# A change to a kernel

A Trainium2 kernel in raw Bass. Each change is traced through the code before it is run; then its result is given, and at the end why.

## The inputs

The reference program's inputs, by name, type and shape:

~~~text
x: float32 [6250, 256]
src: int32 [206250]
dst: int32 [206250]
edge_weight1: float32 [206250, 1]
L0_gnn_W1: float32 [256, 256]
L0_gnn_b1: float32 [256]
L0_gnn_W2: float32 [256, 256]
L0_gnn_b2: float32 [256]
L0_ffn_router_w: float32 [8, 256]
L0_ffn_w1: float32 [8, 256, 256]
L0_ffn_b1: float32 [8, 256]
L0_ffn_w2: float32 [8, 256, 256]
L0_ffn_b2: float32 [8, 256]
~~~

## The kernel

This version passes the check below. Parts that the changes do not touch are left out, as marked.

~~~python
import concourse.bass as bass
from concourse import mybir
from contextlib import ExitStack
F32 = mybir.dt.float32
F16 = mybir.dt.float16
I32 = mybir.dt.int32
ALU = mybir.AluOpType
ACT = mybir.ActivationFunctionType
AX = mybir.AxisListType.X
P = 128
D = 256
HALF = D // P
N_NODES = 6250
N_EDGES = 206250
EXPERTS = 8
TILES = -(-N_NODES // P)
# ... lines 17 to 20 left out
GROUPS_PER_STEP = 3
STEPS = TILES
CHUNKS_PER_STEP = GROUP * GROUPS_PER_STEP
CHUNKS = STEPS * CHUNKS_PER_STEP
GROUPS = STEPS * GROUPS_PER_STEP
CHUNKS_PAD = CHUNKS + GROUP
# ... lines 27 to 31 left out
BATCH = 7
# ... lines 33 to 37 left out
PARTS = GROUPS // PART
# ... lines 39 to 47 left out
def gnn_ffn_kernel(nc, x, src, dst, weight, gnn_w1, gnn_b1, gnn_w2, gnn_b2,
                   router, moe_w1, moe_b1, moe_w2, moe_b2, out):
    ctx = ExitStack()
    with ctx:
# ... lines 52 to 54 left out
        def sem(name):
            if name not in semaphores:
                semaphores[name] = ctx.enter_context(nc.semaphore(name))
            return semaphores[name]
# ... lines 59 to 66 left out
        w_edge = sb("w_edge", [P, CHUNKS_PAD])
        idx = sb("idx", [P, 2, GROUPS_PER_STEP, GROUP], I32)
        base_f = sb("base_f", [P, GROUPS + 1])
        base_i = sb("base_i", [P, GROUPS + 1], I32)
# ... lines 71 to 77 left out
        router_sb = sb("router_sb", [P, HALF, EXPERTS])
        moe_w1_sb = sb("moe_w1_sb", [P, EXPERTS, HALF, D])
        moe_w2_sb = sb("moe_w2_sb", [P, EXPERTS, HALF, D])
        moe_b1_sb = sb("moe_b1_sb", [P, EXPERTS * HALF])
        moe_b2_sb = sb("moe_b2_sb", [EXPERTS, D])
# ... lines 83 to 94 left out
        extent = tmp("extent", [P, 2, GROUPS + 1])
        extent_all = tmp("extent_all", [P, 2, GROUPS + 1])
        span = tmp("span", [P, GROUPS + 1])
        span_max = tmp("span_max", [P, 1])
        span_i = tmp("span_i", [P, 1], I32)
        slack = tmp("slack", [P, GROUPS + 1])
        slack_min = tmp("slack_min", [P, 1])
        tile_due = tmp("tile_due", [P, GROUPS + 3])
        zeros = tmp("zeros", [P, P], F16)
        iota_lo = tmp("iota_lo", [P, LO], F16)
        iota_hi = tmp("iota_hi", [P, HI], F16)
        deg_root = tmp("deg_root", [P, TILES])
        stats = tmp("stats", [P, TILES, 6])
        mean = tmp("mean", [P, TILES])
        var = tmp("var", [P, TILES])
# ... lines 110 to 115 stand in the diff
        s_extent = sem("extent_ready")
        s_extent_all = sem("extent_reduced")
        s_var = sem("variance_ready")
        s_std = sem("deviation_ready")
# ... lines 120 to 126 stand in the diff
                chain[0] += 1
                ins.then_inc(s_chain_v, 1)
            dve.wait_ge(s_chain_v, chain[0])
        with nc.Block() as block:
            @block.sync
            def _(sp):
                sp.dma_start(dst_i[:], dst).then_inc(s_edge, 16)
# ... lines 134 to 140 stand in the diff
            def _(act):
                act.dma_start(w1_sb[:], gnn_w1.rearrange("(k p) n -> p k n", p=P)).then_inc(s_wt, 16)
                act.dma_start(b1_sb[:], gnn_b1.partition_broadcast(P)).then_inc(s_wt, 16)
                act.dma_start(w2_sb[:], gnn_w2.rearrange("(k p) n -> p k n", p=P)).then_inc(s_wt, 16)
                act.dma_start(b2_sb[:], gnn_b2.partition_broadcast(P)).then_inc(s_wt, 16)
                act.dma_start(router_sb[:], router.rearrange("(k p) n -> p k n", p=P)).then_inc(s_moe, 16)
                act.dma_start(moe_b1_sb[:], moe_b1).then_inc(s_moe, 16)
                act.dma_start(moe_b2_sb[:], moe_b2).then_inc(s_moe, 16)
            @block.gpsimd
            def _(pool):
                def iota_of(out, pattern, base=0, per_partition=0):
                    nc.gpsimd.iota(out, pattern=pattern, base=base, channel_multiplier=per_partition,
                                   allow_small_or_imprecise_dtypes=True).then_inc(s_const, 1)
                iota_of(tile_due[:], [[P, STEPS + 1], [0, GROUPS_PER_STEP]], base=-P)
# ... lines 155 to 168 left out
            def _(dve):
# ... lines 170 to 176 left out
                dve_steps(dve,
                          nc.vector.tensor_tensor(span[:], extent_all[:, 0, :], extent_all[:, 1, :], ALU.add),
                          nc.vector.tensor_scalar(base_f[:], extent_all[:, 0, :], -1.0, None, ALU.mult))
                dve_steps(dve,
                          nc.vector.tensor_reduce(span_max[:], span[:, 0:GROUPS], AX, ALU.max),
                          nc.vector.tensor_copy(base_i[:], base_f[:]),
                          nc.vector.tensor_tensor(slack[:], base_f[:], tile_due[:, 1:GROUPS + 2], ALU.subtract))
                dve_steps(dve,
                          nc.vector.tensor_copy(span_i[:], span_max[:]),
                          nc.vector.tensor_reduce(slack_min[:], slack[:, 0:GROUPS], AX, ALU.min))
# ... lines 187 to 191 left out
                dve_steps(dve,
                          nc.vector.tensor_scalar(choice_i[:, 0:1], span_i[:], 1.0, None, ALU.add),
                          nc.vector.tensor_tensor(choice_i[:, 1:2], slack_min[:], span_max[:], ALU.mult))
        def norm_factors_dve(dve):
            dve.wait_ge(s_x, PASSES * 16)
            with dve.Fori(0, PASSES) as it:
# ... lines 198 to 203 left out
            nc.vector.tensor_tensor(mean[:], mean_even, mean_odd, ALU.add).then_inc(s_factor, 1)
            nc.vector.tensor_tensor(gap[:], mean_even, mean_odd, ALU.subtract).then_inc(s_factor, 1)
            nc.vector.tensor_tensor(var[:], squares_even, squares_odd, ALU.add).then_inc(s_factor, 1)
# ... lines 207 to 211 left out
            nc.vector.scalar_tensor_tensor(var[:], gap[:], 0.25, var[:], ALU.mult, ALU.add).then_inc(s_var, 1)
# ... lines 213 to 233 left out
        def degrees_of_windows(temporary):
# ... lines 235 to 240 left out
            base_hi_i = tmp_("base_high_i", [P, GROUPS + 1], I32)
            base_hi = tmp_("base_high", [P, GROUPS + 1], F32)
            low_hot = tmp_("low_hot", [P, PARTS_PER_PASS, PART * GROUP, LOW], F16)
            high_hot = tmp_("high_hot", [P, PARTS_PER_PASS, PART * GROUP, HIGHS], F16)
            blocks = tmp_("count_blocks", [LOWS, GROUPS, BLOCK], F16)
# ... lines 246 to 250 left out
            sets = [(0, P), (P, GROUPS)]
# ... lines 252 to 263 left out
            with nc.Block() as block:
# ... lines 265 to 272 left out
                def _(dve):
# ... lines 274 to 282 left out
                    nc.vector.tensor_tensor(hi_h[:].rearrange("p (g c) -> p g c", c=GROUP),
                                            digit_i[:].rearrange("p (g c) -> p g c", c=GROUP),
                                            bc(base_hi[:].unsqueeze(2), [P, GROUPS + 1, GROUP]),
# ... lines 286 to 290 left out
                    with dve.Fori(0, PARTS // PARTS_PER_PASS) as it:
# ... lines 292 to 300 left out
                    nc.vector.tensor_tensor(dst_rel[:].rearrange("p (g c) -> p g c", c=GROUP),
                                            dst_f[:].rearrange("p (g c) -> p g c", c=GROUP),
                                            bc(base_f[:].unsqueeze(2), [P, GROUPS + 1, GROUP]), ALU.subtract)
# ... lines 304 to 317 left out
                def _(act):
                    with act.Fori(0, PARTS // PARTS_PER_PASS) as it:
# ... lines 320 to 337 left out
                def _(pe):
# ... lines 339 to 344 left out
                    with pe.Fori(0, PARTS // PARTS_PER_PASS) as it:
# ... lines 346 to 379 left out
        def degrees_of_edges(temporary):
# ... lines 381 to 385 left out
            onehot_lo = tmp_("onehot_lo", [P, GROUPS_PER_STEP, GROUP, LO], F16)
            onehot_hi = tmp_("onehot_hi", [P, GROUPS_PER_STEP, GROUP, HI], F16)
# ... lines 388 to 395 left out
            with nc.Block() as block:
# ... lines 397 to 412 left out
                def _(dve):
# ... lines 414 to 422 left out
                    with dve.Fori(0, STEPS) as it:
                        for j in range(GROUPS_PER_STEP):
                            dve.wait_ge(s_used, it * GROUPS_PER_STEP + j + 1)
# ... lines 426 to 437 left out
                def _(pe):
                    pe.sem_inc(s_used, GROUPS_PER_STEP)
                    nc.tensor.matmul(bank[3][0:LO, 0:HI], zeros[:, 0:LO], zeros[:, 0:HI], start=True, stop=False)
                    with pe.Fori(0, STEPS) as it:
                        for j in range(GROUPS_PER_STEP):
                            pe.wait_ge(s_hot, (it * GROUPS_PER_STEP + j) * 2 + 2)
# ... lines 444 to 459 left out
        place = sb("place", [P, GROUPS_PER_STEP, GROUP, WINDOW])
# ... lines 461 to 463 left out
        comb_t = sb("comb_t", [EXPERTS, P])
        def write_first_table():
# ... lines 466 to 472 left out
            with nc.Block() as block:
                @block.sync
                def _(sp):
                    with sp.Fori(0, PASSES) as it:
                        tiles = bass.ds(it * BATCH, BATCH)
                        sp.wait_ge(s_g, it * BATCH + (BATCH + 2))
                        sp.dma_start(table_1_tiles[:, tiles, :], rows[:, tiles, :]).then_inc(s_store, 16)
# ... lines 480 to 484 left out
                def _(act):
# ... lines 486 to 488 left out
                    with act.Fori(0, PASSES) as it:
# ... lines 490 to 497 left out
                def _(pe):
# ... lines 499 to 508 left out
                    pe.sem_inc(s_g, 2)
                    with pe.Fori(0, PASSES) as it:
                        transpose(it * BATCH, 0)
                        for j in range(BATCH):
                            t = it * BATCH + j
                            if j + 1 < BATCH:
                                transpose(t + 1, j + 1)
                            pe.wait_ge(s_xt, t + 3)
                            pe.wait_ge(s_g, t + (1 if j else 2))
                            for k in range(HALF):
                                last = nc.tensor.matmul(bank[3 + j % 2][:, 0:D], buf_b[:, j, k * P:(k + 1) * P],
                                                        w1_sb[:, k, :], start=(k == 0), stop=(k == HALF - 1))
# ... lines 521 to 526 stand in the diff
                            dve.wait_ge(s_h, t + 1)
                            nc.vector.scalar_tensor_tensor(row(t), b1_sb[:], dinv[:, bass.ds(t, 1)],
                                                           bank[3 + j % 2][:, 0:D], ALU.mult, ALU.add)\
                                .then_inc(s_g, 1)
        def windows(tag):
            s_window = sem(f"windows_{tag}")
            def make(dve):
                nc.vector.tensor_copy(base_i[:], base_f[:]).then_inc(s_window, 1)
                nc.vector.tensor_tensor(dst_rel[:].rearrange("p (g c) -> p g c", c=GROUP),
                                        dst_f[:].rearrange("p (g c) -> p g c", c=GROUP),
                                        bc(base_f[:].unsqueeze(2), [P, GROUPS + 1, GROUP]),
                                        ALU.subtract).then_inc(s_window, 1)
                dve.wait_ge(s_window, 2)
            return make
        def edge_sums(tag, table, layer):
            s_idx = [sem(f"indices_{tag}{j}") for j in range(GROUPS_PER_STEP)]
            s_row = [sem(f"rows_gathered_{tag}{j}") for j in range(GROUPS_PER_STEP)]
            s_last = [sem(f"last_rows_gathered_{tag}{j}") for j in range(GROUPS_PER_STEP)]
# ... lines 545 to 551 left out
            def sp_indices(sp, it, j, n):
                sp.wait_ge(s_sum, n + 1)
                sp.dma_start(idx[:, layer, j, :], src[:, bass.ds(it * CHUNKS_PER_STEP + j * GROUP, GROUP)])\
                    .then_inc(s_idx[j], 16)
# ... lines 556 to 564 left out
            def dve_place(dve, it, j, n):
                c = it * CHUNKS_PER_STEP + j * GROUP
                slot = place[:, j % GROUPS_PER_STEP]
# ... lines 568 to 572 left out
                nc.vector.tensor_tensor(slot, slot, bc(w_edge[:, bass.ds(c, GROUP)].unsqueeze(2),
                                                       [P, GROUP, WINDOW]), ALU.mult).then_inc(s_place, 1)
            def dve_add(dve, it, j, n):
                first = dve.value_load(base_i[0:1, bass.ds(it * GROUPS_PER_STEP + j, 1)], min_val=0, max_val=NODES)
# ... lines 577 to 579 left out
                nc.vector.tensor_tensor(window, window, bank[1][:, 0:HALF * WINDOW]
                                        .rearrange("p (k n) -> p k n", k=HALF), ALU.add).then_inc(s_add, 1)
            def act_copy(act, n):
                act.wait_ge(s_sum, n + 1 + GROUPS_PER_STEP)
                nc.scalar.activation(sum_rows[:], bank[0][0:WINDOW, 0:D], ACT.Copy).then_inc(s_copy, 1)
# ... lines 585 to 601 left out
            def wait_added(eng, n):
                eng.wait_ge(s_add, n + 2)
            parts = Parts()
            parts.sp_indices = sp_indices
# ... lines 606 to 609 left out
            parts.act_copy = act_copy
# ... lines 611 to 613 left out
            parts.s_add = s_add
            parts.s_row = s_row
            parts.s_last = s_last
            parts.s_sum = s_sum
            parts.s_turn = s_turn
            return parts
        def sum_edges_in_rounds(tag, table, layer, rounds):
            make_windows = windows(tag)
            e = edge_sums(tag, table, layer)
            s_next = sem(f"next_round_{tag}")
            with nc.Block() as block:
                @block.vector
                def _(dve):
                    make_windows(dve)
                    dve.sem_inc(e.s_add, 1)
                @block.tensor
                def _(pe):
                    pe.sem_inc(e.s_sum, GROUPS_PER_STEP)
            with nc.Fori(0, rounds) as rnd:
                with nc.Block() as block:
                    def steps(eng):
                        with eng.Fori(0, STEPS) as it:
                            for j in range(GROUPS_PER_STEP):
                                step = rnd * STEPS + it
                                yield it, j, step, step * GROUPS_PER_STEP + j
                    @block.sync
                    def _(sp):
                        for it, j, step, n in steps(sp):
                            e.sp_indices(sp, it, j, n)
                    @block.gpsimd
                    def _(pool):
                        for it, j, step, n in steps(pool):
                            e.pool_gather(pool, j, step)
                    @block.vector
                    def _(dve):
                        for it, j, step, n in steps(dve):
                            e.dve_place(dve, it, j, n)
                            e.dve_add(dve, it, j, n)
                        nc.vector.tensor_scalar(base_i[:], base_i[:], float(WINDOW), float(NODES), ALU.add,
                                                ALU.min).then_inc(s_next, 1)
                        nc.vector.tensor_scalar(dst_rel[:], dst_rel[:], -float(WINDOW), None, ALU.add)\
# ... lines 655 to 658 left out
                    def _(act):
                        for it, j, step, n in steps(act):
                            e.act_copy(act, n)
                    @block.tensor
                    def _(pe):
                        for it, j, step, n in steps(pe):
                            e.pe_sum(pe, it, j, n)
                            e.pe_transpose(pe, n)
                with nc.Block() as block:
                    @block.gpsimd
                    def _(pool):
                        pool.dma_reset()
                        for j in range(GROUPS_PER_STEP):
                            pool.sem_clear(e.s_row[j])
                            pool.sem_clear(e.s_last[j])
        def second_table():
            relu_t, biased, table_row, own_row, summed = [buf_a[:, i, :] for i in range(5)]
# ... lines 676 to 696 left out
            def dve_own(dve, m):
                dve.wait_ge(s_own_t, m + 1)
                nc.vector.tensor_tensor(summed.rearrange("p (k n) -> p k n", k=HALF),
                                        bank[4][:, 0:D].rearrange("p (k n) -> p k n", k=HALF),
                                        agg[:, :, bass.ds(m * P, P)], ALU.add).then_inc(s_summed, 1)
            def act_relu(act, m):
                act.wait_ge(s_summed, m + 1)
                nc.scalar.activation(relu_t, summed, ACT.Relu).then_inc(s_relu, 1)
# ... lines 705 to 710 left out
            def dve_bias(dve, m):
                dve.wait_ge(s_u, m + 1)
                nc.vector.scalar_tensor_tensor(biased, bank[2][:, 0:D], dinv[:, bass.ds(m, 1)], b2_sb[:],
                                               ALU.mult, ALU.add).then_inc(s_v, 1)
# ... lines 715 to 739 left out
            parts.act_relu = act_relu
# ... lines 741 to 748 left out
        def expert_tiles():
# ... lines 750 to 752 left out
            logits_p, comb_t_p, bias_p = bank[3][:, 0:EXPERTS], bank[3][0:EXPERTS, P:2 * P], bank[3][:, D:2 * D]
# ... lines 754 to 784 left out
            def chain_restart(dve):
                dve.sem_clear(s_chain)
                chain[0] = 0
# ... lines 788 to 791 left out
            def credits(pe):
                pe.wait_ge(s_moe, 16 * EXPERT_WEIGHTS)
# ... lines 794 to 796 left out
            def sp_load(sp, m, first=False):
                if not first:
                    sp.wait_ge(s_x1, m)
                sp.dma_start(x_in, x[bass.ds(m * P, P), :]).then_inc(s_x, 16)
            def act_relu(act, m, first=False):
                if not first:
                    act.wait_ge(s_rows, m)
                nc.scalar.activation(relu_t.rearrange("p (k n) -> p k n", k=HALF),
                                     agg[:, :, bass.ds(m * P, P)], ACT.Relu).then_inc(s_relu, 1)
            def pe_rows(pe, m):
                pe.wait_ge(s_relu, m + 1)
                for k in range(HALF):
                    last = nc.tensor.transpose(rows_p[:, k * P:(k + 1) * P], relu_t[:, k * P:(k + 1) * P], ident[:])
                last.then_inc(s_rows, 1)
            def dve_residual(dve, m):
                dve.wait_ge(s_rows, m + 1)
                dve.wait_ge(s_x, m * 16 + 16)
                nc.vector.scalar_tensor_tensor(x1, rows_p, dinv[:, bass.ds(m, 1)], x_in, ALU.mult,
                                               ALU.add).then_inc(s_x1, 1)
                dve.wait_ge(s_x1, m + 1)
                step(dve, nc.vector.bn_stats(mstat, x1))
                nc.vector.bn_aggr(mv, mstat).then_inc(s_var, 1)
            def act_std(act, m):
                act.wait_ge(s_var, m + 1)
                nc.scalar.activation(inv_std, mv[:, 1:2], ACT.Sqrt, bias=eps[:, 0:1]).then_inc(s_std, 1)
            def dve_normalise(dve, m, first=False):
                dve.wait_ge(s_std, m + 1)
                step(dve, nc.vector.reciprocal(inv_std, inv_std))
                step(dve, nc.vector.scalar_tensor_tensor(neg_mean, mv[:, 0:1], -1.0, inv_std, ALU.mult, ALU.mult))
                if not first:
                    dve.wait_ge(s_yt, m)
                nc.vector.tensor_scalar(y, x1, inv_std, neg_mean, ALU.mult, ALU.add).then_inc(s_y, 1)
                dve.wait_ge(s_y, m + 1)
                step(dve, nc.vector.tensor_tensor(x1_y, x1, y, ALU.add))
            def pe_y(pe, m, first=False):
                pe.wait_ge(s_y, m + 1)
                if not first:
                    pe.wait_ge(s_yt_sb, m)
                for k in range(HALF):
                    last = nc.tensor.transpose(y_t_p[:, k * P:(k + 1) * P], y[:, k * P:(k + 1) * P], ident[:])
                last.then_inc(s_yt, 1)
            def act_y_t(act, t):
                act.wait_ge(s_yt, t + 1)
                act.wait_ge(s_hid, t * EXPERTS + 1)
                nc.scalar.activation(y_t, y_t_p, ACT.Copy).then_inc(s_yt_sb, 1)
            def pe_logits(pe, t):
                pe.wait_ge(s_yt_sb, t + 1)
                for k in range(HALF):
                    last = nc.tensor.matmul(logits_p, y_t[:, k * P:(k + 1) * P], router_sb[:, k, :],
                                            start=(k == 0), stop=(k == 1))
                last.then_inc(s_logit, 1)
            def dve_logit_max(dve, t):
                dve.wait_ge(s_logit, t + 1)
                nc.vector.tensor_reduce(neg_max, logits_p, AX, ALU.max, negate=True).then_inc(s_nmax, 1)
            def act_exp(act, t):
                act.wait_ge(s_nmax, t + 1)
                nc.scalar.activation(prob, logits_p, ACT.Exp, bias=neg_max, accum_out=exp_sum).then_inc(s_exp, 1)
            def dve_combine(dve, t):
                dve.wait_ge(s_exp, t + 1)
                step(dve, nc.vector.reciprocal(exp_inv, exp_sum))
                step(dve, nc.vector.tensor_scalar(prob, prob, exp_inv, None, ALU.mult))
                step(dve, nc.vector.max(top_p, prob))
                step(dve, nc.vector.max_index(top_u[:], top_p, prob))
                step(dve, nc.vector.tensor_copy(top_i, top_u[:]))
                step(dve, nc.vector.tensor_tensor(pair_sum, top_p[:, 0:1], top_p[:, 1:2], ALU.add))
                step(dve, nc.vector.tensor_scalar(pair_sum, pair_sum, 1e-12, None, ALU.max))
                step(dve, nc.vector.reciprocal(pair_inv, pair_sum))
                step(dve, nc.vector.tensor_scalar(top_w, top_p[:, 0:2], pair_inv, None, ALU.mult))
                step(dve, nc.vector.tensor_scalar(comb_0, iota[:, 0:EXPERTS], top_i[:, 0:1], top_w[:, 0:1],
                                                  ALU.is_equal, ALU.mult))
                step(dve, nc.vector.tensor_scalar(comb_1, iota[:, 0:EXPERTS], top_i[:, 1:2], top_w[:, 1:2],
                                                  ALU.is_equal, ALU.mult))
                nc.vector.tensor_tensor(comb, comb_0, comb_1, ALU.add).then_inc(s_comb, 1)
            def pe_combine_t(pe, t):
                pe.wait_ge(s_comb, t + 1)
                nc.tensor.transpose(comb_t_p, comb, ident[:]).then_inc(s_comb_t, 1)
            def act_combine_t(act, t):
                act.wait_ge(s_comb_t, t + 1)
                nc.scalar.activation(comb_t[:], comb_t_p, ACT.Copy).then_inc(s_comb_sb, 1)
            def pe_bias(pe, t):
                pe.wait_ge(s_comb_sb, t + 1)
                nc.tensor.matmul(bias_p, comb_t[:], moe_b2_sb[:], start=True, stop=True).then_inc(s_bias, 1)
            def dve_total(dve, t):
                dve.wait_ge(s_bias, t + 1)
                step(dve, nc.vector.tensor_tensor(total, bias_p, x1_y, ALU.add))
            def pe_hidden(pe, t, e):
                for f in range(HALF):
                    for k in range(HALF):
                        last = nc.tensor.matmul(hidden_p[e % 2][:, f * P:(f + 1) * P],
                                                moe_w1_sb[:, e, k, f * P:(f + 1) * P],
                                                y_t[:, k * P:(k + 1) * P], start=(k == 0), stop=(k == 1))
                last.then_inc(s_hid, 1)
            def act_gelu(act, t, e):
                act.wait_ge(s_hid, t * EXPERTS + e + 2)
                act.wait_ge(s_exp_y, t * EXPERTS + e + 1)
                for k in range(HALF):
                    nc.scalar.activation(hidden[e % 2][:, k * P:(k + 1) * P],
                                         hidden_p[e % 2][:, k * P:(k + 1) * P], ACT.Gelu,
                                         bias=moe_b1_sb[:, e * HALF + k:e * HALF + k + 1]).then_inc(s_gelu, 1)
            def pe_expert(pe, t, e):
                pe.wait_ge(s_gelu, (t * EXPERTS + e) * HALF + HALF)
                pe.wait_ge(s_acc, t * EXPERTS + e + 1)
                for f in range(HALF):
                    last = nc.tensor.matmul(expert_p[e % 2], hidden[e % 2][:, f * P:(f + 1) * P],
                                            moe_w2_sb[:, e, f, :], start=(f == 0), stop=(f == 1))
                last.then_inc(s_exp_y, 1)
            def dve_expert(dve, t, e):
                dve.wait_ge(s_exp_y, t * EXPERTS + e + 3)
                dve.wait_ge(s_acc, t * EXPERTS + e + 2)
                nc.vector.scalar_tensor_tensor(total, expert_p[e % 2], comb[:, e:e + 1], total,
                                               ALU.mult, ALU.add).then_inc(s_acc, 1)
            def act_store(act, t):
                act.wait_ge(s_acc, (t + 1) * EXPERTS + 2)
                act.dma_start(out[bass.ds(t * P, P), :], total).then_inc(s_store, 16)
            def dve_stored(dve, t):
                dve.wait_ge(s_store, t * 16 + 16)
            parts = Parts()
            parts.chain_restart = chain_restart
            parts.credits = credits
            parts.sp_load = sp_load
            parts.act_relu = act_relu
            parts.pe_rows = pe_rows
            parts.dve_residual = dve_residual
            parts.act_std = act_std
            parts.dve_normalise = dve_normalise
            parts.pe_y = pe_y
            parts.act_y_t = act_y_t
            parts.pe_logits = pe_logits
            parts.dve_logit_max = dve_logit_max
            parts.act_exp = act_exp
            parts.dve_combine = dve_combine
            parts.pe_combine_t = pe_combine_t
            parts.act_combine_t = act_combine_t
            parts.pe_bias = pe_bias
            parts.dve_total = dve_total
            parts.pe_hidden = pe_hidden
            parts.act_gelu = act_gelu
            parts.pe_expert = pe_expert
            parts.dve_expert = dve_expert
            parts.act_store = act_store
            parts.dve_stored = dve_stored
            return parts
        def second_table_alone():
            m_ = second_table()
            with nc.Block() as block:
                @block.sync
                def _(sp):
                    m_.sp_own(sp, 0, first=True)
                    with sp.Fori(1, TILES) as m:
                        m_.sp_own(sp, m)
                @block.scalar
                def _(act):
                    with act.Fori(0, TILES) as m:
                        m_.act_relu(act, m)
                        m_.act_row(act, m)
                        m_.act_stored(act, m)
                @block.vector
                def _(dve):
                    with dve.Fori(0, TILES) as m:
                        m_.dve_own(dve, m)
                        m_.dve_bias(dve, m)
                        m_.dve_self_loops(dve, m)
                @block.tensor
                def _(pe):
                    with pe.Fori(0, TILES) as m:
                        m_.pe_own(pe, m)
# ... lines 963 to 1038 stand in the diff
            m_ = second_table()
            with nc.Block() as block:
                @block.sync
                def _(sp):
                    for it in range(2):
                        for j in range(GROUPS_PER_STEP):
                            e.sp_indices(sp, it, j, group_number(it, j))
                    m_.sp_own(sp, 0, first=True)
                    with sp.Fori(2, STEPS) as it:
                        e.sp_indices(sp, it, 0, group_number(it, 0))
                        e.sp_indices(sp, it, 1, group_number(it, 1))
                        m_.sp_own(sp, it - 1)
                        e.sp_indices(sp, it, 2, group_number(it, 2))
                    m_.sp_own(sp, TILES - 1)
                    for j in range(GROUPS_PER_STEP):
                        next_layer.sp_first_indices(sp, j)
                @block.gpsimd
                def _(pool):
                    with pool.Fori(0, STEPS) as it:
                        for j in range(GROUPS_PER_STEP):
                            e.pool_gather(pool, j, it)
                @block.vector
                def _(dve):
                    def group(it, j):
                        e.dve_place(dve, it, j + 1, group_number(it, j + 1))
                        e.dve_add(dve, it, j, group_number(it, j))
                    dve.sem_inc(e.s_add, 1)
                    e.dve_place(dve, 0, 0, 0)
                    for j in range(GROUPS_PER_STEP):
                        group(0, j)
                    with dve.Fori(1, STEPS) as it:
                        group(it, 0)
                        group(it, 1)
                        e.wait_added(dve, group_number(it, 1))
                        m_.dve_own(dve, it - 1)
                        group(it, 2)
                        m_.dve_bias(dve, it - 1)
                        m_.dve_self_loops(dve, it - 1)
                    e.wait_added(dve, GROUPS - 1)
                    m_.dve_own(dve, TILES - 1)
                    m_.dve_bias(dve, TILES - 1)
                    m_.dve_self_loops(dve, TILES - 1)
                @block.scalar
                def _(act):
                    for j in range(GROUPS_PER_STEP):
                        e.act_copy(act, j)
                    with act.Fori(1, STEPS) as it:
                        e.act_copy(act, group_number(it, 0))
                        e.act_copy(act, group_number(it, 1))
                        m_.act_relu(act, it - 1)
                        e.act_copy(act, group_number(it, 2))
                        m_.act_row(act, it - 1)
                        m_.act_stored(act, it - 1)
                    m_.act_relu(act, TILES - 1)
# ... lines 1093 to 1095 left out
                def _(pe):
                    def group(it, j):
                        e.pe_sum(pe, it, j, group_number(it, j))
                        e.pe_transpose(pe, group_number(it, j))
                    def row(m):
                        m_.pe_product(pe, m)
                        m_.pe_transpose(pe, m)
                        m_.pe_self_loops_done(pe, m)
                    pe.sem_inc(e.s_sum, GROUPS_PER_STEP)
                    for j in range(GROUPS_PER_STEP):
                        group(0, j)
                    with pe.Fori(1, STEPS) as it:
                        group(it, 0)
                        group(it, 1)
                        m_.pe_own(pe, it - 1)
                        group(it, 2)
                        row(it - 1)
                    m_.pe_own(pe, TILES - 1)
# ... lines 1114 to 1134 stand in the diff
                        for j in range(GROUPS_PER_STEP):
# ... lines 1136 to 1254 stand in the diff
            first_layer_beside_table(layer_1, layer_2)
            second_layer_beside_experts(layer_2)
        with nc.Else():
            sum_edges_in_rounds("layer_1", table_1, 0, rounds)
            second_table_alone()
            sum_edges_in_rounds("layer_2", table_2, 1, rounds)
            experts_alone()
def lay_out(x, src, dst, edge_weight1, L0_gnn_W1, L0_gnn_b1, L0_gnn_W2, L0_gnn_b2,
           L0_ffn_router_w, L0_ffn_w1, L0_ffn_b1, L0_ffn_w2, L0_ffn_b2):
    import numpy as np
    def by_partition(edges, fill):
        flat = np.full(CHUNKS_PAD * P, fill, edges.dtype)
# ... lines 1267 to 1271 left out
    b1 = np.asarray(L0_ffn_b1).reshape(EXPERTS * HALF, P).T
    ins = {
# ... lines 1274 to 1276 left out
        "weight": by_partition(np.asarray(edge_weight1)[:, 0], 0),
# ... lines 1278 to 1294 left out
~~~

## The check

Each version is built for the chip and then run in the instruction-level simulator with its race detector on. The run must end, and the outputs must be finite and agree with the reference within bounds. A version can fail by a data race, a semaphore race, a deadlock, NaN or inf, wrong values, a read of memory that it has not written, or a refusal by the build. The simulator fills memory that was never written with NaN and refuses most reads of bytes that still belong to an earlier tile.

## Change 1, to the kernel above

~~~diff
--- before.py
+++ after.py
@@ -110,6 +110,7 @@
         gap = tmp("gap", [P, TILES])
         s_edge = sem("edges_loaded")
         s_wt = sem("weights_loaded")
+        s_weight = sem("edge_weights_loaded")
         s_moe = sem("expert_weights_loaded")
         s_x = sem("x_loaded")
         s_const = sem("constants_ready")
@@ -120,7 +121,7 @@
         s_chain_v = sem("vector_step")
         s_chain_g = sem("gpsimd_step")
         WEIGHTS = 4
-        EXPERT_WEIGHTS = 6
+        EXPERT_WEIGHTS = 5
         chain = [0]
         def dve_steps(dve, *instructions):
             for ins in instructions:
@@ -134,7 +135,7 @@
                 for i in range(PASSES):
                     t = slice(i * BATCH, (i + 1) * BATCH)
                     sp.dma_start(rows[:, t, :], x_tiles[:, t, :]).then_inc(s_x, 16)
-                sp.dma_start(w_edge[:], weight).then_inc(s_moe, 16)
+                sp.dma_start(w_edge[:], weight).then_inc(s_weight, 16)
                 sp.dma_start(moe_w1_sb[:], moe_w1.rearrange("e (k p) n -> p e k n", p=P)).then_inc(s_moe, 16)
                 sp.dma_start(moe_w2_sb[:], moe_w2.rearrange("e (k p) n -> p e k n", p=P)).then_inc(s_moe, 16)
             @block.scalar
@@ -521,6 +522,7 @@
                             last.then_inc(s_h, 1)
                 @block.vector
                 def _(dve):
+                    dve.wait_ge(s_weight, 16)
                     with dve.Fori(0, PASSES) as it:
                         for j in range(BATCH):
                             t = it * BATCH + j
@@ -963,76 +965,106 @@
                         m_.pe_product(pe, m)
                         m_.pe_transpose(pe, m)
                         m_.pe_self_loops_done(pe, m)
-        def act_tile(act, x_, t):
-            x_.act_y_t(act, t)
-            x_.act_exp(act, t)
-            x_.act_relu(act, t + 1)
-            x_.act_gelu(act, t, 0)
+        def act_part_0(act, x_, m):
+            x_.act_y_t(act, m)
+            x_.act_exp(act, m)
+            x_.act_gelu(act, m, 0)
+        def act_part_1(act, x_, t):
             x_.act_gelu(act, t, 1)
+            x_.act_gelu(act, t, 2)
             x_.act_combine_t(act, t)
-            x_.act_gelu(act, t, 2)
             x_.act_gelu(act, t, 3)
             x_.act_gelu(act, t, 4)
-            x_.act_std(act, t + 1)
-            x_.act_gelu(act, t, 5)
-            x_.act_gelu(act, t, 6)
-            x_.act_gelu(act, t, 7)
-            x_.act_store(act, t)
-        def dve_tile(dve, x_, t):
+        def act_part_2(act, x_, t, m):
+            if t is not None:
+                x_.act_gelu(act, t, 5)
+            if m is not None:
+                x_.act_relu(act, m, first=t is None)
+            if t is not None:
+                x_.act_gelu(act, t, 6)
+            if m is not None:
+                x_.act_std(act, m)
+            if t is not None:
+                x_.act_gelu(act, t, 7)
+                x_.act_store(act, t)
+        def dve_part_0(dve, x_, m):
+            x_.dve_logit_max(dve, m)
             x_.chain_restart(dve)
-            x_.dve_logit_max(dve, t)
-            x_.dve_combine(dve, t)
+            x_.dve_combine(dve, m)
+        def dve_part_1(dve, x_, t):
             x_.dve_total(dve, t)
-            x_.dve_expert(dve, t, 0)
-            x_.dve_expert(dve, t, 1)
-            x_.dve_residual(dve, t + 1)
-            x_.dve_expert(dve, t, 2)
-            x_.dve_expert(dve, t, 3)
-            x_.dve_normalise(dve, t + 1)
-            for e in range(4, EXPERTS):
+            for e in (0, 1, 2):
                 x_.dve_expert(dve, t, e)
-            x_.dve_stored(dve, t)
-        def pe_tile(pe, x_, t):
-            x_.pe_logits(pe, t)
-            x_.pe_hidden(pe, t, 0)
-            x_.pe_hidden(pe, t, 1)
-            x_.pe_rows(pe, t + 1)
+        def dve_part_2(dve, x_, t, m):
+            if t is not None:
+                x_.dve_expert(dve, t, 3)
+                x_.dve_expert(dve, t, 4)
+            if m is not None:
+                x_.dve_residual(dve, m)
+            if t is not None:
+                x_.dve_expert(dve, t, 5)
+            if m is not None:
+                x_.dve_normalise(dve, m, first=t is None)
+            if t is not None:
+                x_.dve_expert(dve, t, 6)
+                x_.dve_expert(dve, t, 7)
+                x_.dve_stored(dve, t)
+        def pe_part_0(pe, x_, m):
+            x_.pe_logits(pe, m)
+            x_.pe_hidden(pe, m, 0)
+            x_.pe_hidden(pe, m, 1)
+            x_.pe_expert(pe, m, 0)
+        def pe_part_1(pe, x_, t):
+            x_.pe_hidden(pe, t, 2)
+            x_.pe_expert(pe, t, 1)
             x_.pe_combine_t(pe, t)
-            x_.pe_expert(pe, t, 0)
             x_.pe_bias(pe, t)
-            for e in range(2, EXPERTS):
-                x_.pe_hidden(pe, t, e)
-                x_.pe_expert(pe, t, e - 1)
-                if e == 6:
-                    x_.pe_y(pe, t + 1)
-            x_.pe_expert(pe, t, EXPERTS - 1)
+            x_.pe_hidden(pe, t, 3)
+            x_.pe_expert(pe, t, 2)
+            x_.pe_hidden(pe, t, 4)
+        def pe_part_2(pe, x_, t, m):
+            if t is not None:
+                x_.pe_expert(pe, t, 3)
+                x_.pe_hidden(pe, t, 5)
+                x_.pe_expert(pe, t, 4)
+            if m is not None:
+                x_.pe_rows(pe, m)
+            if t is not None:
+                x_.pe_hidden(pe, t, 6)
+                x_.pe_expert(pe, t, 5)
+                x_.pe_hidden(pe, t, 7)
+                x_.pe_expert(pe, t, 6)
+            if m is not None:
+                x_.pe_y(pe, m, first=t is None)
+            if t is not None:
+                x_.pe_expert(pe, t, 7)
         def experts_alone():
             x_ = expert_tiles()
             with nc.Block() as block:
+                def tiles(eng, part_0, part_1, part_2):
+                    part_2(eng, x_, None, 0)
+                    part_0(eng, x_, 0)
+                    with eng.Fori(0, TILES - 1) as t:
+                        part_1(eng, x_, t)
+                        part_2(eng, x_, t, t + 1)
+                        part_0(eng, x_, t + 1)
+                    part_1(eng, x_, TILES - 1)
+                    part_2(eng, x_, TILES - 1, None)
                 @block.sync
                 def _(sp):
                     x_.sp_load(sp, 0, first=True)
-                    with sp.Fori(0, TILES) as t:
-                        x_.sp_load(sp, t + 1)
+                    with sp.Fori(1, TILES) as m:
+                        x_.sp_load(sp, m)
                 @block.scalar
                 def _(act):
-                    x_.act_relu(act, 0, first=True)
-                    x_.act_std(act, 0)
-                    with act.Fori(0, TILES) as t:
-                        act_tile(act, x_, t)
+                    tiles(act, act_part_0, act_part_1, act_part_2)
                 @block.vector
                 def _(dve):
-                    x_.dve_residual(dve, 0)
-                    x_.dve_normalise(dve, 0, first=True)
-                    with dve.Fori(0, TILES) as t:
-                        dve_tile(dve, x_, t)
+                    tiles(dve, dve_part_0, dve_part_1, dve_part_2)
                 @block.tensor
                 def _(pe):
                     x_.credits(pe)
-                    x_.pe_rows(pe, 0)
-                    x_.pe_y(pe, 0, first=True)
-                    with pe.Fori(0, TILES) as t:
-                        pe_tile(pe, x_, t)
+                    tiles(pe, pe_part_0, pe_part_1, pe_part_2)
         def group_number(it, j):
             return it * GROUPS_PER_STEP + j
         def first_layer_beside_table(e, next_layer):
@@ -1114,21 +1146,41 @@
                     row(TILES - 1)
         def second_layer_beside_experts(e):
             x_ = expert_tiles()
-            LEAD = 2
             with nc.Block() as block:
+                def steps(eng, group, prepare_waits, part_0, part_1, part_2):
+                    for j in range(GROUPS_PER_STEP):
+                        group(0, j)
+                    group(1, 0)
+                    group(1, 1)
+                    prepare_waits(1)
+                    part_2(eng, x_, None, 0)
+                    group(1, 2)
+                    part_0(eng, x_, 0)
+                    with eng.Fori(2, STEPS) as it:
+                        group(it, 0)
+                        part_1(eng, x_, it - 2)
+                        group(it, 1)
+                        prepare_waits(it)
+                        part_2(eng, x_, it - 2, it - 1)
+                        group(it, 2)
+                        part_0(eng, x_, it - 1)
+                    part_1(eng, x_, TILES - 2)
+                    prepare_waits(None)
+                    part_2(eng, x_, TILES - 2, TILES - 1)
+                    part_0(eng, x_, TILES - 1)
+                    part_1(eng, x_, TILES - 1)
+                    part_2(eng, x_, TILES - 1, None)
                 @block.sync
                 def _(sp):
-                    with sp.Fori(1, LEAD) as it:
-                        for j in range(GROUPS_PER_STEP):
-                            e.sp_indices(sp, it, j, group_number(it, j))
+                    for j in range(GROUPS_PER_STEP):
+                        e.sp_indices(sp, 1, j, group_number(1, j))
                     x_.sp_load(sp, 0, first=True)
-                    with sp.Fori(LEAD, STEPS) as it:
+                    with sp.Fori(2, STEPS) as it:
                         e.sp_indices(sp, it, 0, group_number(it, 0))
                         e.sp_indices(sp, it, 1, group_number(it, 1))
                         x_.sp_load(sp, it - 1)
                         e.sp_indices(sp, it, 2, group_number(it, 2))
-                    with sp.Fori(TILES - LEAD, TILES) as t:
-                        x_.sp_load(sp, t + 1)
+                    x_.sp_load(sp, TILES - 1)
                 @block.gpsimd
                 def _(pool):
                     with pool.Fori(0, STEPS) as it:
@@ -1136,119 +1188,27 @@
                             e.pool_gather(pool, j, it)
                 @block.scalar
                 def _(act):
-                    for n in range(LEAD * GROUPS_PER_STEP):
-                        e.act_copy(act, n)
-                    e.wait_added(act, LEAD * GROUPS_PER_STEP - 1)
-                    x_.act_relu(act, 0, first=True)
-                    x_.act_std(act, 0)
-                    with act.Fori(LEAD, STEPS) as it:
-                        t = it - LEAD
-                        x_.act_y_t(act, t)
-                        e.act_copy(act, group_number(it, 0))
-                        x_.act_exp(act, t)
-                        x_.act_gelu(act, t, 0)
-                        x_.act_gelu(act, t, 1)
-                        x_.act_gelu(act, t, 2)
-                        x_.act_combine_t(act, t)
-                        e.act_copy(act, group_number(it, 1))
-                        x_.act_gelu(act, t, 3)
-                        x_.act_gelu(act, t, 4)
-                        e.wait_added(act, group_number(it, 1))
-                        x_.act_relu(act, it - 1)
-                        x_.act_gelu(act, t, 5)
-                        x_.act_std(act, it - 1)
-                        e.act_copy(act, group_number(it, 2))
-                        x_.act_gelu(act, t, 6)
-                        x_.act_gelu(act, t, 7)
-                        x_.act_store(act, t)
-                    e.wait_added(act, GROUPS - 1)
-                    with act.Fori(TILES - LEAD, TILES) as t:
-                        act_tile(act, x_, t)
+                    def group(it, j):
+                        e.act_copy(act, group_number(it, j))
+                    def wait_tile_summed(it):
+                        e.wait_added(act, GROUPS - 1 if it is None else group_number(it, 1))
+                    steps(act, group, wait_tile_summed, act_part_0, act_part_1, act_part_2)
                 @block.vector
                 def _(dve):
-                    def place_next(it, j):
+                    def group(it, j):
                         e.dve_place(dve, it, j + 1, group_number(it, j + 1))
-                    def add(it, j):
                         e.dve_add(dve, it, j, group_number(it, j))
                     dve.sem_inc(e.s_add, 1)
                     e.dve_place(dve, 0, 0, 0)
-                    with dve.Fori(0, LEAD) as it:
-                        for j in range(GROUPS_PER_STEP):
-                            place_next(it, j)
-                            add(it, j)
-                    x_.dve_residual(dve, 0)
-                    x_.dve_normalise(dve, 0, first=True)
-                    with dve.Fori(LEAD, STEPS) as it:
-                        t = it - LEAD
-                        x_.chain_restart(dve)
-                        place_next(it, 0)
-                        x_.dve_logit_max(dve, t)
-                        add(it, 0)
-                        x_.dve_combine(dve, t)
-                        x_.dve_total(dve, t)
-                        x_.dve_expert(dve, t, 0)
-                        x_.dve_expert(dve, t, 1)
-                        place_next(it, 1)
-                        x_.dve_expert(dve, t, 2)
-                        add(it, 1)
-                        x_.dve_expert(dve, t, 3)
-                        x_.dve_expert(dve, t, 4)
-                        x_.dve_residual(dve, it - 1)
-                        place_next(it, 2)
-                        x_.dve_normalise(dve, it - 1)
-                        x_.dve_expert(dve, t, 5)
-                        add(it, 2)
-                        x_.dve_expert(dve, t, 6)
-                        x_.dve_expert(dve, t, 7)
-                        x_.dve_stored(dve, t)
-                    with dve.Fori(TILES - LEAD, TILES) as t:
-                        dve_tile(dve, x_, t)
+                    steps(dve, group, lambda it: None, dve_part_0, dve_part_1, dve_part_2)
                 @block.tensor
                 def _(pe):
-                    def summed(it, j):
+                    def group(it, j):
                         e.pe_sum(pe, it, j, group_number(it, j))
-                    def transposed(it, j):
                         e.pe_transpose(pe, group_number(it, j))
                     pe.sem_inc(e.s_sum, GROUPS_PER_STEP)
                     x_.credits(pe)
-                    with pe.Fori(0, LEAD) as it:
-                        for j in range(GROUPS_PER_STEP):
-                            summed(it, j)
-                            transposed(it, j)
-                    x_.pe_rows(pe, 0)
-                    x_.pe_y(pe, 0, first=True)
-                    with pe.Fori(LEAD, STEPS) as it:
-                        t = it - LEAD
-                        summed(it, 0)
-                        x_.pe_logits(pe, t)
-                        x_.pe_hidden(pe, t, 0)
-                        x_.pe_hidden(pe, t, 1)
-                        transposed(it, 0)
-                        x_.pe_expert(pe, t, 0)
-                        x_.pe_hidden(pe, t, 2)
-                        x_.pe_expert(pe, t, 1)
-                        x_.pe_combine_t(pe, t)
-                        x_.pe_bias(pe, t)
-                        summed(it, 1)
-                        x_.pe_hidden(pe, t, 3)
-                        x_.pe_expert(pe, t, 2)
-                        transposed(it, 1)
-                        x_.pe_hidden(pe, t, 4)
-                        x_.pe_expert(pe, t, 3)
-                        x_.pe_hidden(pe, t, 5)
-                        x_.pe_expert(pe, t, 4)
-                        x_.pe_rows(pe, it - 1)
-                        summed(it, 2)
-                        x_.pe_hidden(pe, t, 6)
-                        x_.pe_expert(pe, t, 5)
-                        transposed(it, 2)
-                        x_.pe_hidden(pe, t, 7)
-                        x_.pe_expert(pe, t, 6)
-                        x_.pe_y(pe, it - 1)
-                        x_.pe_expert(pe, t, 7)
-                    with pe.Fori(TILES - LEAD, TILES) as t:
-                        pe_tile(pe, x_, t)
-        write_first_table()
+                    steps(pe, group, lambda it: None, pe_part_0, pe_part_1, pe_part_2)
         with nc.If(spread == 1):
             layer_1 = edge_sums("layer_1", table_1, 0)
             layer_2 = edge_sums("layer_2", table_2, 1)
~~~

### Trace

1. The hunks, in order.
 - New semaphore `s_weight`.
 - `EXPERT_WEIGHTS` goes from 6 to 5.
 - The `w_edge` DMA increments `s_weight` instead of `s_moe`.
 - The vector block inside `write_first_table` gains `dve.wait_ge(s_weight, 16)`.
 - `act_tile`, `dve_tile` and `pe_tile` become `*_part_0/1/2`. `experts_alone` is rebuilt on `tiles`. Banks for logits, hidden, expert and bias are reused in a new order.
 - `second_layer_beside_experts` is rebuilt on `steps`; `LEAD` goes.
 - The last hunk removes the line `write_first_table()` that stood before `with nc.If(spread == 1):`.

2. Count on `s_moe`. The remaining increments are `router_sb`, `moe_b1_sb` and `moe_b2_sb` from the scalar queue, and `moe_w1_sb` and `moe_w2_sb` from sync. That is five DMAs of 16, so 80, and `credits` waits for `16 * EXPERT_WEIGHTS` = 80. A full 80 means every one of the five has landed. The count closes.

3. `s_weight` reaches 16 from one DMA. Its only wait is the added one inside `write_first_table`. Whether that wait ever executes depends on the call, which step 8 takes up.

4. Load range. Before, `sp_load(sp, t + 1)` ran to t = TILES - 1 = 48 and loaded tile 49. Now `sp.Fori(1, TILES)` loads 1 to 48, and tile 0 comes first. In the merged layer: tile 0, then it = 2..48 loads 1..47, then `x_.sp_load(sp, TILES - 1)` loads 48. The residuals consume tiles 0 to 48. Counts `m * 16 + 16` agree.

5. Does the new order deadlock in one tile? For t = 0: `pe_y` gives `s_yt` 1 and `act_y_t` waits for that and for `s_hid` ≥ 1, which hidden lines 788-796 must credit; `pe_hidden(0, 0)` itself waits through `pe_logits` on `s_yt_sb`. `act_gelu(e)` waits `s_hid` ≥ e + 2, consistent with one credit on `s_hid`. Its wait `s_exp_y` ≥ e + 1 and `dve_expert`'s `s_exp_y` ≥ e + 3 imply two credits there. With them gelu 2 needs `s_exp_y` ≥ 3, met by `pe_expert(0)`, now in `pe_part_0`. Gelu 2 also needs `s_hid` ≥ 4, met by `pe_hidden(t, 2)`, the first call of `pe_part_1`.
 Scalar then does `act_combine_t` after gelu 2; `pe_combine_t` follows `pe_expert(1)`, which needs gelu 1 only. `pe_bias` waits for `act_combine_t`. No cycle appears.

6. `pe_expert(e)` waits `s_acc` ≥ 8t + e + 1, and `dve_expert(e)` waits ≥ 8t + e + 2. Two credits on `s_acc` fit the store's `(t + 1) * EXPERTS + 2`. Then `pe_expert(0)` and `pe_expert(1)` of tile 0 pass without an accumulation, and `pe_expert(2)` needs `s_acc` ≥ 3, so `dve_expert(0)`, which comes after `dve_total`. `dve_total` needs `pe_bias`, issued before `pe_expert(2)`. In tile t, `pe_expert(0)` needs 8t + 1, already past at the end of tile t - 1. This closes, given the credits left out.

7. Part 2 with t = 0, m = 1. Scalar: gelu 5, relu 1, gelu 6, std 1, gelu 7, store. Vector: expert 3 and 4, residual 1, expert 5, normalise 1, expert 6 and 7. PE: expert 3, hidden 5, expert 4, rows 1, hidden 6, expert 5, hidden 7, expert 6, y 1, expert 7. `pe_rows` waits for relu 1, which waits on gelu 5 and hence hidden 5, earlier on PE. `dve_residual` waits for rows 1, which comes before expert 5. Gelu 7 follows std 1, which needs residual 1. Expert 6 follows gelu 6, before std. `pe_y` waits for normalise 1, whose inputs precede it. No cycle is seen.
 `chain_restart` now follows `dve_logit_max`; the clear is on the vector engine, and `step` uses `s_chain` in a body left out. The chained steps of residual, normalise and total come after the previous restart and before the next, in a fixed count per trip. For the prologue, normalise 0 precedes the first restart.

8. Who now writes `table_1`? The diff contains `-        write_first_table()` and no added line calls it. The function definition stays, with its added wait, and `with nc.If(spread == 1):` follows immediately after the helper functions. The printed store into the table is `sp.dma_start(table_1_tiles[:, tiles, :], rows[:, tiles, :]).then_inc(s_store, 16)`, inside the uncalled function. A second call in left-out code would have run it twice in the passing version, incrementing its named semaphores twice; no printed line shows one.

9. Who reads it? Both branches do: `layer_1 = edge_sums("layer_1", table_1, 0)` and `sum_edges_in_rounds("layer_1", table_1, 0, rounds)`. `pool_gather` collects rows of `table` by the indices in `idx`. The first trip, n = 0, gathers rows from DRAM that nothing wrote, which the simulator fills with NaN.

10. The lost call also takes the `s_weight` wait with it. `dve_place` reads `w_edge[:, bass.ds(c, GROUP)]` in its multiply, and no printed wait covers the DMA. Is that met first as a race? The DMA is issued in the opening block, long before; the passing version also shows no `s_moe` wait on vector before layer 1, and its only printed one is PE's `credits`. Lines 568 to 572 are left out. So an unordered read is possible as a report, but the printed lines rank it below the NaN. The waits on `w1_sb` and its neighbours inside the function go as well.

11. Weighing. The reordered expert pipeline closes on its counts. The removed `write_first_table()` leaves `table_1` unwritten on every schedule, so the first group's gather reads NaN. Forecast: it fails by NaN on the way. A data race on `w_edge`, or a refusal of the gather as a read of unwritten memory, are the alternatives, in that order.

Verdict before the run: it produces NaN or inf (chance of passing: 3 in 100).

### Result

The version failed with a data race.

~~~text
RaceCondition: Single-core race (core 0)
READ(w_edge) without proper synchronization with prior op WRITE(w_edge) that updates edge_weights_loaded to 16, but this READ only waited on edge_weights_loaded >= 0. The prior op is SDMA packets on HWDGE queue of SP (qSPDynamicHW) engines 0,1,2,3,4,5,6,7,8,9,10,11,12,13,14,15 (#8 on engine 0).
Prior Instruction I-60 :  SP DMACopy out=[dt.float32@w_edge_set:[[1628, 128], [1, 1628]]] in=[dt.float32@in_weight_set:[[1628, 128], [1, 1628]]] queue=qSPDynamicHW mode=Copy oob_is_err=True cce_op=AluOpType.bypass single_packet=False ant_dge_precooked=True  update:S[edge_weights_loaded]+=16
Current Instruction I-1520 : DVE TensorTensor wait:S[edge_columns_layer_1]>=1 out=[dt.float32@place_set:[[2112, 128], [1, 704]]] in=[dt.float32@place_set:[[2112, 128], [1, 704]], dt.float32@w_edge_set:[[1628, 128], [1, 11], [0, 64]]] op=AluOpType.mult  update:S[placed_layer_1]++1
~~~

## Trying a fix

Steps 8 and 10 found it: the removed `write_first_table()` call holds the only printed `s_weight` wait. Hence I-1520, layer 1's `w_edge` multiply in `dve_place`, waited only for `edge_weights_loaded` >= 0, while I-60 raises it to 16. Restoring the call also fills `table_1`.

~~~diff
--- before.py
+++ after.py
@@ -1210,4 +1210,5 @@
                     x_.credits(pe)
                     steps(pe, group, lambda it: None, pe_part_0, pe_part_1, pe_part_2)
+        write_first_table()
         with nc.If(spread == 1):
             layer_1 = edge_sums("layer_1", table_1, 0)
~~~

The call runs before both branches, so the vector engine waits for `s_weight` >= 16 ahead of every `dve_place`, and `table_1` is written before it is gathered. The five `s_moe` transfers still total 80. The remaining risk is the reordered expert pipeline, whose credits and bank choices are partly left out and which the early race kept from running. Its printed counts close, so a pass is likely. Chance of passing: 91 in 100.

The patched version passed the check.

The pass confirms that the restored call cures the fault: it emits the `s_weight` wait before both branches and writes `table_1` again. It also ran the reordered expert pipeline, though not each branch or hunk alone; the patched version was not run on a chip. The change keeps its own semaphore and its new order. The table's vector loop still waits for `w_edge`, which it does not read in its printed lines; a wait ahead of layer 1's first `dve_place` in each branch would order the read as well.

## Why change 1 failed

The deciding rule is in the DMA page of the Trainium skill: only the full 16 says that all the data has landed, and a compute instruction's program position says nothing about a DMA in flight. The reader itself, or something ordered before it, has to wait for a count that shows the data has landed.

A chip could read stale weights (not run), and would gather from an unwritten `table_1` anyway. Before change 1 the load counted on `s_moe`; no printed line shows what ordered this read there.

The trace in hindsight. Step 10 reached the pair and then ranked it wrongly; step 11 carried the error into the forecast. Step 10 said that an unordered read "is possible as a report" and set it below the NaN, resting on "The DMA is issued in the opening block, long before" and on lines 568 to 572 being left out. Issue is not completion, and the detector judges ordering, not elapsed time.

The left-out lines hold no wait on this count: `s_weight` is new in this diff, the DMA increments nothing else, and the only added wait on it is in the uncalled function. No printed line orders the read in another way, so the race was the report to expect; that nothing left out orders it is shown by the message.

That this report can come first was readable too: each group's `dve_place` comes before its `dve_add` on the vector engine, and its multiply reads `place` and `w_edge`, not the table. It needs no gathered row, so it can be reached before the gather reads NaN.

Steps 8 and 9 name a real second fault, the unwritten `table_1`, which the same restored call mends in the patched version. The counts of steps 2 and 4 stand, and the passing run bears out the order that steps 5 to 7 found free of cycles.

To carry over. When a change moves a DMA's increment to a new semaphore, list every wait on that name and check that the function holding it is still called before the first reader of the buffer. Unchanged code cannot wait on a name that the change introduces.
